# Last shared-expert unit: PE transpose of the hidden activations through PSUM in place of the DMA transpose, with a reordered final output tile

A Trainium2 kernel in raw Bass, reviewed for correctness before it was run.

## The reference

~~~python
import numpy as np
import jax
import jax.numpy as jnp
def _softmax(x, axis=-1):
    return jax.nn.softmax(x, axis=axis)
def _gelu(x):
    return jax.nn.gelu(x, approximate=True)
def _silu(x):
    return jax.nn.silu(x)
def _sigmoid(x):
    return jax.nn.sigmoid(x)
def _layernorm(x, axis=-1, eps=1e-05):
    m = jnp.mean(x, axis=axis, keepdims=True)
    v = jnp.var(x, axis=axis, keepdims=True)
    return (x - m) / jnp.sqrt(v + eps)
def _scatter_add(tgt, idx, src, axis=0):
    return tgt.at[idx].add(src)
def _segment_sum(src, seg, n):
    return jax.ops.segment_sum(src, seg, n)
kernel_name = 'mk_xattn_ffn_d1_seqx_r4_061976'
def setup_inputs(seed: int=0):
    np.random.seed(seed)
    _w = jnp.asarray
    def _rec_inputs():
        import jax
        import jax.numpy as jnp
        _rk = jax.random.key(seed)
        x = 7.22e-05 + 1 * jax.random.normal(jax.random.fold_in(_rk, 1), (8, 256, 512), jnp.float32)
        _lenS = 256 - jax.random.randint(jax.random.fold_in(_rk, 7), (8,), 0, max(1, 256 // 4) + 1, jnp.int32)
        _lenS2 = 256 - jax.random.randint(jax.random.fold_in(_rk, 8), (8,), 0, max(1, 256 // 4) + 1, jnp.int32)
        _ctx_2048P = jax.random.normal(jax.random.fold_in(_rk, 11), (8, 16, 512), jnp.float32)
        _ctx_2048c = jax.random.dirichlet(jax.random.fold_in(_rk, 511), 0.3 * jnp.ones((16,), jnp.float32), (8, 256))
        _ctx_2048t = jnp.einsum('bsk,bkd->bsd', _ctx_2048c, _ctx_2048P)
        _ctx_2048t = _ctx_2048t * jax.lax.rsqrt(jnp.mean(jnp.square(_ctx_2048t)) + 1e-12) * 0.953939
        ctx_2048 = 4.13588e-05 + 0.999923 * (_ctx_2048t + 0.3 * jax.random.normal(jax.random.fold_in(_rk, 611), (8, 256, 512), jnp.float32))
        return (x, ctx_2048)
    x, ctx_2048 = _rec_inputs()
    def _L0_xattn_setup():
        import jax, jax.numpy as jnp
        import numpy as np
        import math
        EMBED = 512
        HEADS = 32
        GROUPS = 8
        GROUP_HEADS = HEADS // GROUPS
        HEAD_DIM = EMBED // HEADS
        B, S = (4, 256)
        key = jax.random.key(seed)
        ks = jax.random.split(key, 8)
        sc = 0.02
        return {'q': jax.random.normal(ks[0], (B, S, EMBED), jnp.float32), 'k': jax.random.normal(ks[1], (B, S, EMBED), jnp.float32), 'v': jax.random.normal(ks[2], (B, S, EMBED), jnp.float32), 'Wq': jax.random.normal(ks[3], (EMBED, EMBED), jnp.float32) * sc, 'Wk': jax.random.normal(ks[4], (GROUPS * HEAD_DIM, EMBED), jnp.float32) * sc, 'Wv': jax.random.normal(ks[5], (GROUPS * HEAD_DIM, EMBED), jnp.float32) * sc, 'Wfc': jax.random.normal(ks[6], (EMBED, EMBED), jnp.float32) * sc, 'bfc': jnp.zeros((EMBED,), jnp.float32)}
    _L0_xattn_all = _L0_xattn_setup()
    _L0_xattn_in = {k: v for k, v in _L0_xattn_all.items() if k in ('Wq', 'Wk', 'Wv', 'Wfc', 'bfc')}
    del _L0_xattn_all
    def _L0_ffn_setup():
        import jax, jax.numpy as jnp
        import numpy as np
        N_EXPERTS = 8
        TOP_K = 2
        N_GROUP = 4
        TOPK_GROUP = 2
        ROUTED_SCALE = 1.0
        def _group_limited_topk(scores):
            T, N = scores.shape
            E = N // N_GROUP
            group_scores = scores.reshape(T, N_GROUP, E).max(axis=-1)
            _, gidx = jax.lax.top_k(group_scores, TOPK_GROUP)
            gmask = jax.nn.one_hot(gidx, N_GROUP, dtype=scores.dtype).sum(1)
            smask = jnp.repeat(gmask, E, axis=1)
            masked = jnp.where(smask > 0, scores, jnp.zeros((), scores.dtype))
            topk_w, topk_i = jax.lax.top_k(masked, TOP_K)
            return (topk_w, topk_i)
        key = jax.random.key(seed)
        ks = jax.random.split(key, 8)
        B, S, H, F, FS, N = (2, 256, 512, 352, 704, N_EXPERTS)
        std = jnp.float32(0.02)
        return {'hidden_states': jax.random.normal(ks[0], (B, S, H), jnp.float32), 'gate_weight': jax.random.normal(ks[1], (N, H), jnp.float32) * std, 'gate_w': jax.random.normal(ks[2], (N, F, H), jnp.float32) * std, 'up_w': jax.random.normal(ks[3], (N, F, H), jnp.float32) * std, 'down_w': jax.random.normal(ks[4], (N, H, F), jnp.float32) * std, 'sh_gate_w': jax.random.normal(ks[5], (FS, H), jnp.float32) * std, 'sh_up_w': jax.random.normal(ks[6], (FS, H), jnp.float32) * std, 'sh_down_w': jax.random.normal(ks[7], (H, FS), jnp.float32) * std}
    _L0_ffn_all = _L0_ffn_setup()
    _L0_ffn_in = {k: v for k, v in _L0_ffn_all.items() if k in ('gate_weight', 'gate_w', 'up_w', 'down_w', 'sh_gate_w', 'sh_up_w', 'sh_down_w')}
    del _L0_ffn_all
    return {'x': x, 'ctx_2048': ctx_2048, 'L0_xattn_Wq': _L0_xattn_in['Wq'], 'L0_xattn_Wk': _L0_xattn_in['Wk'], 'L0_xattn_Wv': _L0_xattn_in['Wv'], 'L0_xattn_Wfc': _L0_xattn_in['Wfc'], 'L0_xattn_bfc': _L0_xattn_in['bfc'], 'L0_ffn_gate_weight': _L0_ffn_in['gate_weight'], 'L0_ffn_gate_w': _L0_ffn_in['gate_w'], 'L0_ffn_up_w': _L0_ffn_in['up_w'], 'L0_ffn_down_w': _L0_ffn_in['down_w'], 'L0_ffn_sh_gate_w': _L0_ffn_in['sh_gate_w'], 'L0_ffn_sh_up_w': _L0_ffn_in['sh_up_w'], 'L0_ffn_sh_down_w': _L0_ffn_in['sh_down_w']}
def reference(x, ctx_2048, L0_xattn_Wq, L0_xattn_Wk, L0_xattn_Wv, L0_xattn_Wfc, L0_xattn_bfc, L0_ffn_gate_weight, L0_ffn_gate_w, L0_ffn_up_w, L0_ffn_down_w, L0_ffn_sh_gate_w, L0_ffn_sh_up_w, L0_ffn_sh_down_w):
    import jax
    import jax.numpy as jnp
    def _L0_xattn_ref(q, k, v, Wq, Wk, Wv, Wfc, bfc):
        import jax, jax.numpy as jnp
        import numpy as np
        import math
        EMBED = 512
        HEADS = 32
        GROUPS = 8
        GROUP_HEADS = HEADS // GROUPS
        HEAD_DIM = EMBED // HEADS
        B, S = (4, 256)
        N, S_, _ = q.shape
        qh = (q @ Wq.T).reshape(N, S_, HEADS, HEAD_DIM).transpose(0, 2, 1, 3)
        kh = (k @ Wk.T).reshape(N, S_, GROUPS, HEAD_DIM).transpose(0, 2, 1, 3)
        vh = (v @ Wv.T).reshape(N, S_, GROUPS, HEAD_DIM).transpose(0, 2, 1, 3)
        kh = jnp.repeat(kh, GROUP_HEADS, axis=1)
        vh = jnp.repeat(vh, GROUP_HEADS, axis=1)
        score = jnp.einsum('bhqd,bhkd->bhqk', qh, kh) / math.sqrt(HEAD_DIM)
        attn = jax.nn.softmax(score, axis=-1)
        out = jnp.einsum('bhqk,bhkd->bhqd', attn, vh)
        out = out.transpose(0, 2, 1, 3).reshape(N, S_, EMBED)
        return out @ Wfc.T + bfc
    def _L0_ffn_ref(hidden_states, gate_weight, gate_w, up_w, down_w, sh_gate_w, sh_up_w, sh_down_w):
        import jax, jax.numpy as jnp
        import numpy as np
        N_EXPERTS = 8
        TOP_K = 2
        N_GROUP = 4
        TOPK_GROUP = 2
        ROUTED_SCALE = 1.0
        def _group_limited_topk(scores):
            T, N = scores.shape
            E = N // N_GROUP
            group_scores = scores.reshape(T, N_GROUP, E).max(axis=-1)
            _, gidx = jax.lax.top_k(group_scores, TOPK_GROUP)
            gmask = jax.nn.one_hot(gidx, N_GROUP, dtype=scores.dtype).sum(1)
            smask = jnp.repeat(gmask, E, axis=1)
            masked = jnp.where(smask > 0, scores, jnp.zeros((), scores.dtype))
            topk_w, topk_i = jax.lax.top_k(masked, TOP_K)
            return (topk_w, topk_i)
        B, S, H = hidden_states.shape
        h = hidden_states.reshape(-1, H)
        logits = h.astype(jnp.float32) @ gate_weight.astype(jnp.float32).T
        scores = jax.nn.softmax(logits, axis=-1)
        topk_w, topk_i = _group_limited_topk(scores)
        topk_w = (topk_w * ROUTED_SCALE).astype(h.dtype)
        wmat = (jax.nn.one_hot(topk_i, N_EXPERTS, dtype=topk_w.dtype) * topk_w[..., None]).sum(axis=1)
        g = jnp.einsum('th,nfh->ntf', h, gate_w)
        u = jnp.einsum('th,nfh->ntf', h, up_w)
        e = jnp.einsum('ntf,nhf->nth', jax.nn.silu(g) * u, down_w)
        routed = jnp.einsum('nth,tn->th', e, wmat)
        sg = h @ sh_gate_w.T
        su = h @ sh_up_w.T
        shared = jax.nn.silu(sg) * su @ sh_down_w.T
        return (routed + shared).reshape(B, S, H)
    x = x + _L0_xattn_ref(_layernorm(x, axis=-1), ctx_2048, ctx_2048, L0_xattn_Wq, L0_xattn_Wk, L0_xattn_Wv, L0_xattn_Wfc, L0_xattn_bfc)
    x = x + _L0_ffn_ref(_layernorm(x, axis=-1), L0_ffn_gate_weight, L0_ffn_gate_w, L0_ffn_up_w, L0_ffn_down_w, L0_ffn_sh_gate_w, L0_ffn_sh_up_w, L0_ffn_sh_down_w)
    return x
_drawn_inputs = setup_inputs
def setup_inputs(seed=0):
    import zlib
    import numpy as np
    out = dict(_drawn_inputs(seed))
    spreads = {'L0_xattn_bfc': (0.0, 0.1)}
    factors = {'L0_xattn_Wq': 7.54,
     'L0_xattn_Wk': 7.594,
     'L0_ffn_gate_weight': 5.648,
     'L0_ffn_gate_w': 4.899,
     'L0_ffn_up_w': 4.799,
     'L0_ffn_down_w': 4.803,
     'L0_ffn_sh_gate_w': 4.299,
     'L0_ffn_sh_up_w': 4.216,
     'L0_ffn_sh_down_w': 4.208}
    for name, (base, spread) in spreads.items():
        noise = np.random.default_rng([zlib.crc32(name.encode()), seed]).standard_normal(out[name].shape)
        drawn = base * np.exp(spread * noise) if base else spread * noise
        out[name] = jnp.asarray(drawn.astype(out[name].dtype))
    for name, factor in factors.items():
        out[name] = (out[name] * factor).astype(out[name].dtype)
    return out
~~~

## The kernel before

This version passed the check below.

Parts that the change does not touch are left out, as marked.

~~~python
from contextlib import ExitStack
import concourse.bass as bass
from concourse import mybir
F32 = mybir.dt.float32
BF16 = mybir.dt.bfloat16
I32 = mybir.dt.int32
F16 = mybir.dt.float16
ALU = mybir.AluOpType
ACT = mybir.ActivationFunctionType
AX = mybir.AxisListType
P = 128
D = 512
KD = D // P
BATCH, SEQ = 8, 256
T = BATCH * SEQ
TILES = T // P
HEADS, GROUPS, HD = 32, 8, 16
HPG = HEADS // GROUPS
SCALE = HD ** -0.5
EPS = 1e-5
NE, F = 8, 352
SH = 2
FT = [(0, 128), (128, 128), (256, 96)]
GU_W = KD * 2 * F
HALF = GU_W // 2
CUTS = 2 * (NE + SH)
X_SCALE = 1024.0
TOP_EXP = 14
NF = len(FT)
FP = NF * P
DN_W = NF * D
ROOT_BITS = float(0x5F3759DF + (15 << 23))
SLOTS = 2 * T // P + NE - 1
BLOCKS, BT = 4, 512
TPB = BT // P
KQ = 1 + KD
PARTS_Q = (0, 0, 1)
PARTS_K = (0, 1, 0)
STACK = len(PARTS_Q) * HD
ROWS = STACK + 2
SIDES, SIDE = 2, P // 2
MG, HH, UB = 2, 2, BT // SEQ
UG = MG * UB
UNITS = BLOCKS * KD
NM = 2 * SIDES * MG * HH * UB
XT_BANKS = (6, 7, 1, 2)
Q_BANKS = ((1, 2, 3, 4),) * 3 + ((2, 3, 4, 2),)
ONE = 2.0 ** 15
Q_CUT = 2.0 ** -20
K_TOP = 11
FILLS = 4
VW = 32
FREE = 16
HELD = 5
CUTS_P2 = CUTS - 2 * HELD
EARLY = TILES // 2
CUT_W = 8
PA, PB, PC = SH * EARLY, SLOTS, SH * (TILES - EARLY)
def build(nc, x, ctxT, wqT, wkvT, wfcT, bfc, gwT, wgu, wdn, out):
    def dram(name, shape, dt=F32):
        return nc.dram_tensor(name, shape, dt, kind="Internal").ap()
# ... lines 62 to 74 left out
    with ExitStack() as ctx:
        def sb(name, shape, dt=F32):
            return ctx.enter_context(nc.sbuf_tensor("sb_" + name, shape, dt))
        def sem(name):
            return ctx.enter_context(nc.semaphore(name))
        psum = ctx.enter_context(nc.psum_tensor("psum", [P, 8 * 512], F32))
# ... lines 81 to 200 left out
        WQ = BLOCKS
# ... lines 202 to 204 left out
        MXT = 2 * P
        res_in, x2_sb, xn2_sb = [row(0), row(1)], [row(2), row(3)], [row(4), row(5)]
        lnT = [row(6), row(7)]
        xb_sb = lnT
        ln16 = [zero_row[:].bitcast(F16), ln16_sb[:].bitcast(F16)]
        w_max_rows = row(6)[0:NE + SH, 0:P]
        tok_in, xT, mid, late = [row(0), row(1)], [row(2), row(3)], [row(4), row(5)], [row(6), row(7)]
        slot_in = late
        first_xT = [a.bitcast(F16) for a in a_in]
        xT = [x.bitcast(F16) for x in xT]
        late_xT = [x.bitcast(F16) for x in tok_in]
        gather_1, gather_2, res_out = [[words((4 * j + q) * D, D) for q in range(4)] for j in range(3)]
        cmp_a = rows[:, 4 * D:6 * D]
        cmp_b = rows[:, 6 * D:8 * D]
        h_sb = [sb(f"h{i}", [P, FP]) for i in range(2)]
        h16 = [h[:].bitcast(F16).rearrange("p (s f) -> p s f", s=2) for h in h_sb]
        silu_out = [h[:].rearrange("p (s f) -> p s f", s=2)[:, :, 0:F // 2] for h in h_sb]
        def two_parts(bank_):
            return bank_[:, 0:F].rearrange("p (s f) -> p s f", s=2)
        hT = [sb(f"hT{i}", [P, 2, NF, P], F16) for i in range(2)]
        route = sb("route", [P, 3, TILES, NE])
        logits, score, pos = route[:, 0], route[:, 1], route[:, 2]
        tile_inv = route[:].rearrange("p a t e -> p (a t e)")[:, 0:(SLOTS + 1) * NE]
        wsel = sb("wsel", [P, TILES, NE])
        sel = sb("sel", [P, TILES, NE])
        run_a = sb("run_a", [P, TILES, NE])
        run_b = sb("run_b", [P, TILES, NE])
        t_tile = sb("t_tile", [P, 4, TILES])
        gmax = sb("gmax", [P, TILES, NE // 2])
        grank = sb("grank", [P, TILES, NE // 2])
        cnt = sb("cnt", [P, 6, NE])
        slot_e = sb("slot_e", [P, 1, SLOTS + 1])
        run_c = t_tile[:, 3, :]
        tile_cmp = sb("tile_cmp", [P, (SLOTS + 1) * NE])
        w1 = sb("w1", [P, TILES])
        w2 = sb("w2", [P, TILES])
        p_i = sb("p_i", [P, 2, TILES], I32)
        p1_i, p2_i = p_i[:, 0, :], p_i[:, 1, :]
        spare = ones[:]
        lane_iota, tok_id = spare[:, 0:P // 2].bitcast(F16), spare[:, P // 2:P // 2 + TILES]
        slot_tok = sb("slot_tok", [P, SLOTS], I32)
        reverse = sb("reverse", [P, NE])
        lane_i = grank[:].rearrange("p t g -> p (t g)")[:, 0:2 * TILES].bitcast(I32)
        slot_lane = gmax[:].rearrange("p t g -> p (t g)")[:, 0:2 * TILES]
# ... lines 249 to 301 left out
        soft_in, soft_exp, sel_done, pre_ready, slots_done, offs_done = (
            sem("soft_in"), sem("soft_exp"), sem("sel_done"), sem("pre_ready"), sem("slots_done"), sem("offs_done"))
        wq_ld, NM_SEEN = nm_in[0:2], (16, 16, 0, 0)
        wq_squared, SOFT_SEEN = soft_in, 2
        iotas, hot_ready, table_ready, toks_done = sem("iotas"), sem("hot_ready"), sem("table_ready"), sem("toks_done")
        dn_ld_last, FC_SEEN = w_fc, 48
        x2_ld, sx_ld, MAX_SEEN = max_ld[0:2], max_ld[2:4], 16 * CUTS // 4
        base_st = [sem(f"base_st{s}") for s in range(2)]
        g_ready, u_ready, sil_done = sem("g_ready"), sem("u_ready"), sem("sil_done")
        dn_done, y_evac = sem("dn_done"), sem("y_evac")
        slot_ld = [sem(f"slot_ld{s}") for s in range(2)]
        xt_ready, xt_evac = sem("xt_ready"), sem("xt_evac")
        y_st = [sem(f"y_st{s}") for s in range(2)]
        lx_ld, LX_SEEN = c_ld, (16, 32)
        cx2_ld, CX2_SEEN = c_first, 32
        gat_ld = [sem(f"gat_ld{q}") for q in range(4)]
        out_done = sem("out_done")
        out_st, OUT_SEEN = x_ld + [w_q], (32, 16, 16, 0)
        B0, C0 = PA, PA + PB
        GU_BANKS = [(0, 1), (2, 3)]
        Y_BANKS = [4, 5]
        XT_BANK = 7
        TOTAL = PA + PB + PC
        def shared_inv(c):
            return w_inv[:, NE + c:NE + c + 1]
        block = ctx.enter_context(nc.Block())
        @block.sync
        def _(sp):
            def load_ctx(n):
                s = n % 2
                if n >= 2:
                    sp.wait_ge(v_ready, n - 1)
                if n == 0:
                    for k in range(KD):
                        sp.dma_start(wkv_sb[:, k, :], wkvT[:, k, :]).then_inc(c_first[k], 16)
                        sp.dma_start(cxT[s][:, k, :], ctxT[n, :, k, :]).then_inc(c_first[k], 16)
                else:
                    sp.dma_start(cxT[s], ctxT[n]).then_inc(c_ld[s], 16)
            def load_x_block(n):
                if n >= 3:
                    sp.wait_ge(xT_ready, TPB * (n - 2))
                sp.dma_start(x_in[n % 3], x_blocks[n]).then_inc(x_ld[n % 3], 16)
            def load_half(h):
# ... lines 345 to 373 left out
            def load_unit(n, m):
                for side in range(SIDES):
                    for i in range(len(PARTS_Q)):
                        at = SIDE * side + HD * i
                        sp.dma_start(
                            q_st[m][at:at + HD].rearrange("d g h t -> d (g h t)"),
                            q_parts[PARTS_Q[i], m, bass.ds(n, 1)]
                            .rearrange("o (d a x) t -> (o a) d (x t)", d=HD, a=SIDES)[side]).then_inc(st_ld[m], 16)
                        sp.dma_start(
                            k_st[m][at:at + HD].rearrange("d g t -> d (g t)"),
# ... lines 384 to 452 left out
            load_res_rows(0, 1)
            def tile_of(dram_tiles, t):
                return dram_tiles[bass.ds(t, 1)].rearrange("o p d -> (o p) d")
            def store_lnT(t, s):
                sp.wait_ge(ln16_done, t + 1)
                sp.dma_start(tile_of(xnT_dram, t), ln16[s]).then_inc(lnt_stored[s], 16)
            def store_x2(t, s):
                sp.wait_ge(x2_done, t + 1)
                sp.dma_start(tile_of(x2_dram, t), x2_sb[s]).then_inc(x2_stored[s], 16)
            def store_xn2(t, s):
                sp.wait_ge(ln2_done, t + 1)
                sp.dma_start(tile_of(xn2_dram, t), xn2_sb[s]).then_inc(xn2_stored[s], 16)
            for t in range(2):
                sp.wait_ge(ota_ready, t + 2)
# ... lines 467 to 478 left out
            LAST_PAIR = TILES // 2 - 2
# ... lines 480 to 497 left out
            def load_shared(t, s):
                sp.dma_start(xT[s], tile_of(xnT_dram, t)).then_inc(sx_ld[s], 16)
            def load_res_x2(t, s):
                sp.dma_start(tok_in[s], tile_of(x2_dram, t)).then_inc(x2_ld[s], 16)
            def store_base(t, s):
                sp.wait_ge(y_evac, 2 * t + 2)
                sp.dma_start(tile_of(x2_dram, t), tok_in[s]).then_inc(base_st[s], 16)
            for t in range(2):
                load_res_x2(t, t)
                load_shared(t + 2, t)
            def h_rows(w):
                s = w % 2
                sp.wait_ge(h_cut, w + 1)
                if w >= 2:
                    sp.wait_ge(dn_done, w - 1)
                sp.dma_start(hT[s][:].rearrange("p a j t -> p (a j) t"), h_sb[s][:].bitcast(F16),
                             transpose=True).then_inc(hT_ld[s], 16)
# ... lines 515 to 541 left out
            def load_late(m, s):
                sp.dma_start(late_xT[s], tile_of(xnT_dram, m + EARLY)).then_inc(lx_ld[s], 16)
            def store_slots(n, s):
                sp.wait_ge(y_evac, B0 + 1 + n)
                sp.dma_start(tile_of(slot_y_tiles, n), mid[s]).then_inc(y_st[s], 16)
            def load_res(t, q):
                sp.dma_start(res_out[q], tile_of(x2_dram, t)).then_inc(cx2_ld[q], 16)
            def store_out(t, done, q):
                sp.wait_ge(out_done, done + 1)
                sp.dma_start(tile_of(out_tiles, t), gather_2[q]).then_inc(out_st[q], 16)
            for w in range(B0, C0):
                if w == B0:
# ... lines 554 to 557 left out
                if w == B0 + 2:
                    for s in range(2):
                        sp.wait_ge(base_st[s], 16 * EARLY // 2)
                        load_late(s, s)
                if w >= B0 + 2:
                    store_slots(w - B0 - 2, w % 2)
            def store_pair(m, side):
                store_out(m + side * EARLY, 2 * m + side, 2 * (m % 2) + side)
            def load_pair(m, side):
                load_res(m + side * EARLY, 2 * (m % 2) + side)
            for w in range(C0, TOTAL):
                m, c = (w - C0) // 2, (w - C0) % 2
                if c == 0 and m >= 2:
                    store_pair(m - 2, 1)
                    load_pair(m, 1)
                if c == 1 and m + 2 < EARLY:
                    sp.wait_ge(u_ready, w + 1)
                    load_late(m + 2, m % 2)
                if c == 1 and m >= 1:
                    store_pair(m - 1, 0)
                    if m + 1 < EARLY:
                        load_pair(m + 1, 0)
                h_rows(w)
                if m == 0:
                    store_slots(w - B0 - 2, w % 2)
                    if c == 1:
                        for first in range(2):
                            for side in range(2):
                                load_pair(first, side)
            store_pair(EARLY - 2, 1)
            for side in range(2):
                store_pair(EARLY - 1, side)
            for q in range(4):
                sp.wait_ge(out_st[q], OUT_SEEN[q] + 16 * EARLY // 2)
        @block.gpsimd
        def _(pool):
            def select(out_, pattern, op, base_, mult_):
                nc.gpsimd.affine_select(out=out_, in_=out_, compare_op=op, fill=0.0, base=base_,
                                        pattern=pattern, channel_multiplier=mult_).then_inc(pstep, 1)
            for s in range(2):
                nc.gpsimd.memset(h_sb[s][:], 0.0)
            nc.gpsimd.memset(zero_row[:], 0.0).then_inc(consts, 1)
            nc.gpsimd.memset(ident[:], 1.0)
            nc.gpsimd.memset(tri[:], 1.0)
            nc.gpsimd.memset(lower[:], 1.0)
            nc.gpsimd.memset(ones[:], 1.0).then_inc(pstep, 1)
            pool.wait_ge(pstep, 1)
            select(ident[:], [[-1, P]], ALU.is_equal, 0, 1)
            select(tri[:], [[1, P]], ALU.is_gt, 0, -1)
            select(lower[:], [[1, NE // 2], [-1, NE // 2]], ALU.is_gt, 0, 0)
            nc.gpsimd.iota(iota_f[:], [[1, SLOTS + 1]], base=0, channel_multiplier=0,
                           allow_small_or_imprecise_dtypes=True).then_inc(pstep, 1)
            pool.wait_ge(pstep, 5)
# ... lines 611 to 617 left out
            for s in range(4):
                for side in range(SIDES):
                    nc.gpsimd.memset(k_st[s][SIDE * side + SIDE // 2:SIDE * (side + 1)], ONE).then_inc(kones, 1)
            pool.wait_ge(kones, 4 * SIDES)
            for n in range(2, BLOCKS):
# ... lines 623 to 710 left out
            def gather_slot(m):
                if m >= 2:
                    pool.wait_ge(xt_ready, m - 1)
                nc.gpsimd.indirect_dma_start(
                    out=slot_in[m % 2], out_offset=None, in_=xn2_rows,
# ... lines 716 to 723 left out
            for q in range(2 * EARLY):
                t, buf = q // 2 + q % 2 * EARLY, q % 4
                if q >= 4:
                    pool.wait_ge(out_st[buf], OUT_SEEN[buf] + 16 * (q // 4))
                elif q > 0:
                    pool.wait_ge(u_ready, C0 + 2 + q)
                for to, idx in ((gather_1[buf], p1_i), (gather_2[buf], p2_i)):
                    nc.gpsimd.indirect_dma_start(
                        out=to, out_offset=None, in_=slot_y,
                        in_offset=bass.IndirectOffsetOnAxis(ap=idx[:, t:t + 1], axis=0)).then_inc(gat_ld[buf], 16)
        @block.scalar
        def _(act):
# ... lines 736 to 779 left out
            SQUARES = ((1, 1, 1, 1, 1), (2, 2, 0, 1, 0), (2, 1, 1, 1, 0), (2, 1, 1, 1, 0))
# ... lines 781 to 812 left out
            def attn_out(G):
                act.wait_ge(pv_ready, G + 1)
                if G >= 4:
                    act.wait_ge(ot_ready, G // 2 - 1)
                nc.scalar.copy(o_raw[G % 4], bank[6][:, 0:SEQ]).then_inc(pv_evac, 1)
            for G in range(UNITS * UG):
                n = G // (UG * KD)
# ... lines 820 to 829 left out
            def ot_evac(t, s):
                act.wait_ge(ota_ready, t + 1)
                nc.scalar.copy(oT[s], bank[s][:].rearrange("p (k t) -> p k t", k=KD)).then_inc(ota_evac, 1)
            def lnt_out(t, s, stored):
                act.wait_ge(lnt_ready, t + 1)
                act.wait_ge(lnt_stored[s], stored * 16 + FREE)
                nc.scalar.activation(ln16[s][:, 0:D], bank[4 + s][:], ACT.Copy, scale=X_SCALE)
                nc.scalar.copy(lnT[s], bank[4 + s][:]).then_inc(lnt_evac, 1)
            def gate_out(t, s):
                act.wait_ge(gate_ready, t + 1)
                nc.scalar.copy(logits[:, bass.ds(t, 1), :], bank[6 + s][:, 0:NE].unsqueeze(1)).then_inc(gate_evac, 1)
            def std2(t):
                act.wait_ge(var_done, t + (BLOCKS + 1))
# ... lines 843 to 881 left out
            def hidden_high(w, par):
                act.wait_ge(h_factor, w + 1)
                nc.scalar.activation(h16[par][:, 0, 0:F], bank[GU_BANKS[par][1]][:, 0:F], ACT.Copy,
                                     scale=h_scale[:, par:par + 1]).then_inc(h_high, 1)
            def cut_down(e):
                if e == 0:
# ... lines 888 to 903 left out
            silu(0, 0, 0, shared_inv(0))
            gate_out(TILES - 2, 0)
            square(0, 0)
            hidden_high(0, 0)
            lnt_out(TILES - 1, 1, TILES // 2 - 1)
            silu(1, 1, 0, shared_inv(1))
            gate_out(TILES - 1, 1)
            square(1, 1)
            hidden_high(1, 1)
            act.wait_ge(soft_in, 1 + SOFT_SEEN)
            nc.scalar.activation(score, score, ACT.Exp).then_inc(soft_exp, 1)
            assert TOTAL % 2 == 1 and B0 % 2 == 0 and C0 % 2 == 1
            for w in range(2, B0):
                unit(w, w % 2, w // 2, shared_inv(w % 2), None if w < CUT_W else lambda: cut_down(w - CUT_W))
            with act.Fori(B0 // 2, C0 // 2) as i:
                for par in range(2):
                    unit(i * 2 + par, par, i, inv_now[:, par, 0:1])
            unit(C0 - 1, 0, C0 // 2, inv_now[:, 0, 0:1])
            with act.Fori(C0 // 2, (TOTAL - 1) // 2) as i:
                for par in range(2):
                    unit(i * 2 + (par + 1), 1 - par, i + par, shared_inv(par))
        @block.tensor
        def _(pe):
            def project_k(n):
                if n > 0:
                    pe.wait_ge(rest_done, n * KQ + 1)
                    pe.wait_ge(c_ld[n % 2], 16 * ((n + 1) // 2))
                for k in range(KD):
                    if n == 0:
                        pe.wait_ge(c_first[k], 32)
                    mm = nc.tensor.matmul(bank[0], wkv_sb[:, k, 0:P], cxT[n % 2][:, k, :], start=(k == 0), stop=(k == KD - 1))
                mm.then_inc(kq_ready, 1)
            def project_v(n, a):
                for k in range(KD):
                    mm = nc.tensor.matmul(bank[5][:, a * P:(a + 1) * P], cxT[n % 2][:, k, a * P:(a + 1) * P],
                                          wkv_sb[:, k, P:2 * P], start=(k == 0), stop=(k == KD - 1))
                if a == TPB - 1:
                    mm.then_inc(v_ready, 1)
            def project_q(n, m, between=None):
                if n > 0:
                    pe.wait_ge(rest_done, n * KQ + Q_BANKS[n][m] + 1)
                else:
                    pe.wait_ge(wq_low, m + 1)
# ... lines 947 to 952 left out
                for k in range(KD):
# ... lines 954 to 956 left out
                    if k == KD - 1:
                        mm.then_inc(kq_ready, 1)
                    if between is not None and k % 2 == 1:
                        between(k // 2)
            def top_transpose(c, at):
                nc.tensor.transpose(at[0:1, 0:P], kq_max[:, c:c + 1], ident[:]).then_inc(kq_t, 1)
            def top_back(i, at):
                pe.wait_ge(kq_row_done, i + 1)
                nc.tensor.transpose(at[:, P:P + 1], kq_row[i % 2], ident[0:1, 0:1]).then_inc(kq_tt, 1)
            def max_fill(v, s, j, qt, banks=(0, 2)):
                two = banks[0] != banks[1]
# ... lines 968 to 970 left out
                for side in reversed(range(SIDES)):
                    for h in range(HH):
                        lo, hi = SIDE * side, SIDE * side + STACK
                        mm = nc.tensor.matmul(bank[banks[qt] + side][:, h * SEQ:(h + 1) * SEQ],
                                              q_st[s][lo:hi, g, h, b * SEQ + qt * P:b * SEQ + (qt + 1) * P],
                                              k_st[s][lo:hi, g, b * SEQ:(b + 1) * SEQ], start=True, stop=True,
                                              tile_position=(lo, 0))
                mm.then_inc(max_ready, 1)
            def unit_ready(v, s, n):
                pe.wait_ge(st_ld[s], (n + 1) * (16 * 2 * SIDES * len(PARTS_Q)))
            def max_transpose(v, par, to):
                pe.wait_ge(max_done, v * (2 * UG) + 2 * UG)
                nc.tensor.transpose(bank[to][0:NM, MXT:MXT + P], mx[par], ident[:]).then_inc(mxt_ready, 1)
            def x_transpose(n, a):
                if n < 2:
# ... lines 986 to 990 left out
                for k in range(KD):
                    tr = nc.tensor.transpose(bank[XT_BANKS[a]][:, k * P:(k + 1) * P],
                                             x_in[n % 3][:, a, k * P:(k + 1) * P], ident[:])
                tr.then_inc(xT_ready, 1)
            for n in range(BLOCKS):
                last = n == BLOCKS - 1
# ... lines 997 to 1043 left out
            def pv_part(G, kt):
# ... lines 1045 to 1054 left out
                if kt == 1:
                    mm.then_inc(pv_ready, 1)
            def pair_transpose(G):
                pe.wait_ge(pv_evac, G + 2)
# ... lines 1059 to 1064 left out
                for b in range(UB):
                    for qt in range(2):
                        tr = nc.tensor.transpose(bank[7][:, (2 * b + qt) * P:(2 * b + qt + 1) * P],
                                                 o_raw[(G + b) % 4][:, qt * P:(qt + 1) * P], ident[:])
                tr.then_inc(ot_ready, 1)
            pe.wait_ge(rest_done, KQ * BLOCKS + 1)
            unit_ready(2, 2, 0)
# ... lines 1072 to 1113 left out
            LAST = UNITS * UG - 1
# ... lines 1115 to 1150 left out
            for t in range(2):
                ot_transpose(t + 1, (t + 1) % 2, (t + 1) // 2)
                out_project(t, t)
                if t == 0:
                    pe.wait_ge(dn_max_done, NE + SH)
                    nc.tensor.transpose(bank[5][0:NE + SH, 0:P], dn_max[:], ident[:]).then_inc(w_max_t, 1)
                else:
                    pe.wait_ge(w_max_b, 2)
                    nc.tensor.transpose(bank[5][:, P:P + NE + SH], w_max_rows,
                                        ident[0:NE + SH, 0:NE + SH]).then_inc(w_max_tt, 1)
            for t in range(2, 4):
                if t == 3:
# ... lines 1163 to 1180 left out
            def gate_up(w, par, x_T, gu):
                if not (isinstance(w, int) and w < 2):
                    pe.wait_ge(h_cut, w - 1)
                for which, ready in ((0, g_ready), (1, u_ready)):
                    for k in range(KD):
                        for n, (xp, wp) in enumerate(((0, 0), (0, 1), (1, 0))):
                            mm = nc.tensor.matmul(bank[GU_BANKS[par][which]][:, 0:F],
                                                  x_T[:, xp * D + k * P:xp * D + (k + 1) * P], gu(wp, k, which),
                                                  start=(k == 0 and n == 0), stop=(k == KD - 1 and n == 2))
                    mm.then_inc(ready, 1)
            def down(w, par, n, dn):
                pe.wait_ge(hT_ld[par], n * 16 + 16)
                if not (isinstance(w, int) and w < 2):
                    pe.wait_ge(y_evac, w - 1)
                for j in range(NF):
                    for n, (hp, wp) in enumerate(((0, 0), (0, 1), (1, 0))):
                        mm = nc.tensor.matmul(bank[Y_BANKS[par]][:], hT[par][:, hp, j, :], dn(wp, j),
                                              start=(j == 0 and n == 0), stop=(j == NF - 1 and n == 2))
                mm.then_inc(dn_done, 1)
            def shared_gu(c):
                def columns(part, k, which):
                    at = 2 * (SHGU0 + c * GU_W) + part * GU_W + (2 * k + which) * F
                    return weights16[:, at:at + F]
                return columns
            def shared_dn(c):
                return lambda part, j: dn_place(NE + c, part)[:, j * D:(j + 1) * D]
            def routed_gu(m):
# ... lines 1208 to 1234 left out
            def count_tokens():
                pe.wait_ge(sel_done, 1)
                flat = sel[:].rearrange("p t e -> p (t e)")
                nc.tensor.matmul(bank[XT_BANK][:, 0:P], tri[:], flat, start=True, stop=True)
                nc.tensor.matmul(bank[XT_BANK][:, P:2 * P], ones[:], flat, start=True, stop=True).then_inc(pre_ready, 1)
            def fill_table():
                pe.wait_ge(hot_ready, 1)
                for n in range(2 * TILES):
                    mm = nc.tensor.matmul(bank[XT_BANK][:, 2 * P:2 * P + SLOTS], lane_hot[:, n, :],
                                          block_tok[n // TILES][:, n % TILES, :], start=(n == 0), stop=(n == 2 * TILES - 1))
                mm.then_inc(table_ready, 1)
            def early_tile(t, s, n, first=None, second=None):
                early_up(t, s, n, 0)
# ... lines 1248 to 1259 left out
            def slot_transpose(m, s, n):
# ... lines 1261 to 1263 left out
                for k in range(KD):
                    tr = nc.tensor.transpose(bank[XT_BANK][:, k * P:(k + 1) * P], slot_in[s][:, k * P:(k + 1) * P],
                                             ident[:])
                tr.then_inc(xt_ready, 1)
            def slot_up(m, s):
                pe.wait_ge(xt_evac, m + 1)
# ... lines 1270 to 1292 left out
            def late_up(m, s, n, c):
                if c == 0:
                    pe.wait_ge(lx_ld[s], n * 16 + (16 + LX_SEEN[s]))
                gate_up(m * 2 + (C0 + c), (C0 + c) % 2, late_xT[s], shared_gu(c))
            def late_down(m, c):
                down(m * 2 + (C0 + c), (C0 + c) % 2, m + (C0 + c) // 2, shared_dn(c))
            late_up(0, 0, 0, 0)
            slot_down(SLOTS - 2, 1, (SLOTS - 2) // 2)
            late_up(0, 0, 0, 1)
            slot_down(SLOTS - 1, 0, (SLOTS - 1) // 2)
            late_up(1, 1, 0, 0)
            late_down(0, 0)
            late_up(1, 1, 0, 1)
            late_down(0, 1)
            with pe.Fori(1, (TILES - EARLY) // 2) as i:
                for r in range(2):
                    m = i * 2 + r
                    late_up(m, r, i, 0)
                    late_down(m - 1, 0)
                    late_up(m, r, i, 1)
                    late_down(m - 1, 1)
            for c in range(2):
                late_down(TILES - EARLY - 1, c)
        @block.vector
        def _(dve):
            def chain(start):
                count = [0]
                def link(ins):
                    count[0] += 1
                    ins.then_inc(step, 1)
                    dve.wait_ge(step, start + count[0])
                link.count = count
                return link
            def newton(link, n, r):
                v, sd, a, b = var_e[:, 0:n], std[:, 0:n], rs_a[:, 0:n], rs_b[:, 0:n]
                link(nc.vector.reciprocal(a, sd))
                if n == 1:
                    link(nc.vector.tensor_scalar(b, a, a, v, ALU.mult, ALU.mult))
                else:
                    link(nc.vector.tensor_tensor(b, a, a, ALU.mult))
                    link(nc.vector.tensor_tensor(b, b, v, ALU.mult))
                link(nc.vector.tensor_scalar(b, b, -0.5, 1.5, ALU.mult, ALU.add))
                if n == 1:
                    link(nc.vector.tensor_scalar(r, a, b, None, ALU.mult))
# ... lines 1337 to 1609 left out
            GR = NE // 2
# ... lines 1611 to 1733 left out
            def early_sum(w):
# ... lines 1735 to 1737 left out
                else:
                    dve.wait_ge(y_evac, w)
                add_down(w, c, w % 4, tok_in[t % 2])
            def early_low(w):
# ... lines 1742 to 1816 left out
            def slot_evac(m, s):
                dve.wait_ge(xt_ready, m + 1)
                dve.wait_ge(u_ready, B0 - 2 if isinstance(m, int) and m == 0 else m + (B0 - 1))
                nc.vector.tensor_scalar(xT[s][:, 0:D], bank[XT_BANK][:], X_SCALE, None, ALU.mult).then_inc(xt_first, 1)
# ... lines 1821 to 1824 left out
            def slot_result(m, s, n):
                dve.wait_ge(dn_done, m + (B0 + 1))
                dve.wait_ge(y_factor, m + (B0 + 1))
                dve.wait_ge(y_st[s], n * 16 + FREE)
                nc.vector.tensor_scalar(mid[s], bank[Y_BANKS[s]][:], y_scale[:, s:s + 1], None, ALU.mult).then_inc(y_evac, 1)
            def slot_unit(m, s):
                hidden(m + B0, s, inv_now[:, s, 0:1])
# ... lines 1832 to 1862 left out
            def early_out(m, q, n, base_):
                dve.wait_ge(cx2_ld[q], n * 16 + (16 + CX2_SEEN))
                dve.wait_ge(gat_ld[q], n * 32 + 32)
                dve_link = chain(base_)
                dve_link(nc.vector.scalar_tensor_tensor(res_out[q], gather_1[q], w1[:, bass.ds(m, 1)], res_out[q],
                                                        ALU.mult, ALU.add))
                nc.vector.scalar_tensor_tensor(gather_2[q], gather_2[q], w2[:, bass.ds(m, 1)], res_out[q],
                                               ALU.mult, ALU.add).then_inc(out_done, 1)
            def late_sum(m, c, q, n):
                if c == 0:
                    dve.wait_ge(cx2_ld[q], n * 16 + (16 + CX2_SEEN))
                else:
                    dve.wait_ge(y_evac, m * 2 + (C0 + 1))
                add_down(m * 2 + (C0 + c), (C0 + c) % 2, (C0 + c) % 2, res_out[q])
            def late_out(m, q, n, base_):
                dve.wait_ge(y_evac, m * 2 + (C0 + 2))
                dve.wait_ge(gat_ld[q], n * 32 + 32)
                dve_link = chain(base_)
                dve_link(nc.vector.scalar_tensor_tensor(res_out[q], gather_1[q], w1[:, bass.ds(m + EARLY, 1)],
                                                        res_out[q], ALU.mult, ALU.add))
                nc.vector.scalar_tensor_tensor(gather_2[q], gather_2[q], w2[:, bass.ds(m + EARLY, 1)], res_out[q],
                                               ALU.mult, ALU.add).then_inc(out_done, 1)
            def late_unit(m, c):
                hidden(m * 2 + (C0 + c), (C0 + c) % 2, shared_inv(c))
                hidden_factor(m * 2 + (C0 + c), (C0 + c) % 2)
            def late_low(m, c):
                hidden_low(m * 2 + (C0 + c), (C0 + c) % 2)
            def late_factor(m, c):
                par = (C0 + c) % 2
                down_factor(m * 2 + (C0 + c), par, shared_dn_inv(c), par, m * 2 + (C0 + c - 1))
            token_weights()
            links4 = links + LN2_STEPS * TILES + route_link.count[0]
            for c in range(2):
                m = SLOTS - 2 + c
                late_unit(0, c)
                late_low(0, c)
                slot_result(m, m % 2, m // 2)
                late_factor(0, c)
            late_unit(1, 0)
            late_low(1, 0)
            late_sum(0, 0, 1, 0)
            late_factor(1, 0)
            late_unit(1, 1)
            early_out(0, 0, 0, links4)
            late_low(1, 1)
            late_sum(0, 1, 1, 0)
            late_factor(1, 1)
            with dve.Fori(1, (TILES - EARLY) // 2) as i:
                for r in range(2):
                    m = i * 2 + r
                    last, n = 2 * (1 - r), i + r - 1
                    late_unit(m, 0)
                    late_out(m - 2, 2 * r + 1, i - 1, (m - 2) * 2 + (links4 + 1))
                    late_low(m, 0)
                    late_sum(m - 1, 0, last + 1, n)
                    late_factor(m, 0)
                    late_unit(m, 1)
                    early_out(m - 1, last, n, (m - 1) * 2 + links4)
                    late_low(m, 1)
                    late_sum(m - 1, 1, last + 1, n)
                    late_factor(m, 1)
            m = TILES - EARLY - 1
            q, n = 2 * (m % 2), m // 2
            late_out(m - 1, 2 * ((m - 1) % 2) + 1, (m - 1) // 2, (m - 1) * 2 + links4 + 1)
            early_out(m, q, n, m * 2 + links4)
            late_sum(m, 0, q + 1, n)
            late_sum(m, 1, q + 1, n)
            late_out(m, q + 1, n, m * 2 + links4 + 1)
def _inputs(x, ctx, Wq, Wk, Wv, Wfc, bfc, gate, gate_w, up_w, down_w, sh_gate, sh_up, sh_down):
    import numpy as np
    def contraction_first(w):
        return np.ascontiguousarray(w.T.reshape(KD, P, -1).transpose(1, 0, 2))
    def dims_first(w):
        return np.ascontiguousarray(w.reshape(GROUPS, HD, D).transpose(1, 0, 2).reshape(-1, D))
    def sides_first(w):
        return np.ascontiguousarray(w.reshape(KD, MG, SIDES, HH, HD, D).transpose(0, 4, 2, 1, 3, 5).reshape(-1, D))
    ctxT = np.ascontiguousarray(ctx.reshape(T, D).T.reshape(KD, P, BLOCKS, BT).transpose(2, 1, 0, 3))
    gates = np.concatenate([gate_w, sh_gate.reshape(SH, F, D)])
    ups = np.concatenate([up_w, sh_up.reshape(SH, F, D)])
    gu = np.stack([gates, ups], 1)
    gu = gu.reshape(NE + SH, 2, F, KD, P).transpose(0, 4, 3, 1, 2).reshape(NE + SH, P, GU_W)
    downs = np.concatenate([down_w, sh_down.reshape(D, SH, F).transpose(1, 0, 2)]).transpose(0, 2, 1)
    padded = np.zeros((NE + SH, FP, D), np.float32)
    padded[:, 0:F] = downs
    dn = padded.reshape(NE + SH, NF, P, D).transpose(0, 2, 1, 3).reshape(NE + SH, P, DN_W)
    return {
        "x": np.ascontiguousarray(x.reshape(T, D)), "ctxT": ctxT, "wqT": contraction_first(sides_first(Wq)),
        "wkvT": np.ascontiguousarray(np.concatenate([contraction_first(dims_first(Wk)), contraction_first(Wv)], 2)),
        "wfcT": contraction_first(Wfc), "bfc": np.ascontiguousarray(bfc), "gwT": contraction_first(gate),
        "wgu": np.ascontiguousarray(gu), "wdn": np.ascontiguousarray(dn),
    }
def kernel(x, ctx_2048, L0_xattn_Wq, L0_xattn_Wk, L0_xattn_Wv, L0_xattn_Wfc, L0_xattn_bfc, L0_ffn_gate_weight,
# ... lines 1955 to 1963 left out
    args = [nc.dram_tensor(k, v.shape, mybir.dt.from_np(v.dtype), kind="ExternalInput").ap() for k, v in arrays.items()]
    out = nc.dram_tensor("out", (T, D), F32, kind="ExternalOutput").ap()
# ... lines 1966 to 1969 left out
~~~

## The change

The tail of the kernel waits on a DMA transpose of the last unit's hidden rows, then on the down projection, and only then combines the final token tile. This version transposes the last hidden rows on the tensor engine into a free PSUM bank, using an fp16 identity kept in the no longer needed `tri` tile. The scalar engine evacuates the high half and the vector engine the low half into `hT[0]`. The final tile's two gathered expert rows are now added before the shared results, so that only one short add and the store follow the last matmul.

~~~diff
--- before.py
+++ after.py
@@ -223,8 +223,9 @@
             return bank_[:, 0:F].rearrange("p (s f) -> p s f", s=2)
         hT = [sb(f"hT{i}", [P, 2, NF, P], F16) for i in range(2)]
         route = sb("route", [P, 3, TILES, NE])
         logits, score, pos = route[:, 0], route[:, 1], route[:, 2]
+        ident16 = tri[:].bitcast(F16)[:, 0:P]
         tile_inv = route[:].rearrange("p a t e -> p (a t e)")[:, 0:(SLOTS + 1) * NE]
         wsel = sb("wsel", [P, TILES, NE])
         sel = sb("sel", [P, TILES, NE])
         run_a = sb("run_a", [P, TILES, NE])
@@ -319,8 +320,9 @@
         out_st, OUT_SEEN = x_ld + [w_q], (32, 16, 16, 0)
         B0, C0 = PA, PA + PB
         GU_BANKS = [(0, 1), (2, 3)]
         Y_BANKS = [4, 5]
+        last_hT = bank[6].bitcast(F16)[:, 0:2 * FP].rearrange("p (a j t) -> p a j t", a=2, j=NF)
         XT_BANK = 7
         TOTAL = PA + PB + PC
         def shared_inv(c):
             return w_inv[:, NE + c:NE + c + 1]
@@ -576,18 +578,21 @@
                 if c == 1 and m >= 1:
                     store_pair(m - 1, 0)
                     if m + 1 < EARLY:
                         load_pair(m + 1, 0)
-                h_rows(w)
+                if w < TOTAL - 1:
+                    h_rows(w)
                 if m == 0:
                     store_slots(w - B0 - 2, w % 2)
                     if c == 1:
                         for first in range(2):
                             for side in range(2):
                                 load_pair(first, side)
             store_pair(EARLY - 2, 1)
-            for side in range(2):
-                store_pair(EARLY - 1, side)
+            store_pair(EARLY - 1, 0)
+            q = 2 * ((EARLY - 1) % 2) + 1
+            sp.wait_ge(y_evac, TOTAL)
+            sp.dma_start(tile_of(out_tiles, TILES - 1), gather_2[q]).then_inc(out_st[q], 16)
             for q in range(4):
                 sp.wait_ge(out_st[q], OUT_SEEN[q] + 16 * EARLY // 2)
         @block.gpsimd
         def _(pool):
@@ -921,8 +926,11 @@
             unit(C0 - 1, 0, C0 // 2, inv_now[:, 0, 0:1])
             with act.Fori(C0 // 2, (TOTAL - 1) // 2) as i:
                 for par in range(2):
                     unit(i * 2 + (par + 1), 1 - par, i + par, shared_inv(par))
+            act.wait_ge(dn_done, TOTAL - 2)
+            act.wait_ge(xt_ready, SLOTS + 1)
+            nc.scalar.copy(hT[0][:, 0, :, :], last_hT[:, 0, :, :]).then_inc(h_high, 1)
         @block.tensor
         def _(pe):
             def project_k(n):
                 if n > 0:
@@ -1310,10 +1318,22 @@
                     late_up(m, r, i, 0)
                     late_down(m - 1, 0)
                     late_up(m, r, i, 1)
                     late_down(m - 1, 1)
-            for c in range(2):
-                late_down(TILES - EARLY - 1, c)
+            late_down(TILES - EARLY - 1, 0)
+            pe.wait_ge(h_cut, TOTAL)
+            for a in range(2):
+                for j in range(NF):
+                    tr = nc.tensor.transpose(last_hT[:, a, j, :], h16[0][:, a, j * P:(j + 1) * P], ident16)
+            tr.then_inc(xt_ready, 1)
+            pe.wait_ge(h_high, TOTAL + 1)
+            pe.wait_ge(h_cut, TOTAL + 1)
+            pe.wait_ge(y_evac, TOTAL - 2)
+            for j in range(NF):
+                for n, (hp, wp) in enumerate(((0, 0), (0, 1), (1, 0))):
+                    mm = nc.tensor.matmul(bank[Y_BANKS[0]][:], hT[0][:, hp, j, :], shared_dn(1)(wp, j),
+                                          start=(j == 0 and n == 0), stop=(j == NF - 1 and n == 2))
+            mm.then_inc(dn_done, 1)
         @block.vector
         def _(dve):
             def chain(start):
                 count = [0]
@@ -1890,8 +1910,9 @@
             def late_factor(m, c):
                 par = (C0 + c) % 2
                 down_factor(m * 2 + (C0 + c), par, shared_dn_inv(c), par, m * 2 + (C0 + c - 1))
             token_weights()
+            nc.vector.tensor_copy(ident16, ident[:])
             links4 = links + LN2_STEPS * TILES + route_link.count[0]
             for c in range(2):
                 m = SLOTS - 2 + c
                 late_unit(0, c)
@@ -1922,13 +1943,23 @@
                     late_sum(m - 1, 1, last + 1, n)
                     late_factor(m, 1)
             m = TILES - EARLY - 1
             q, n = 2 * (m % 2), m // 2
+            dve.wait_ge(xt_ready, SLOTS + 1)
+            nc.vector.tensor_copy(hT[0][:, 1, :, :], last_hT[:, 1, :, :]).then_inc(h_cut, 1)
             late_out(m - 1, 2 * ((m - 1) % 2) + 1, (m - 1) // 2, (m - 1) * 2 + links4 + 1)
             early_out(m, q, n, m * 2 + links4)
-            late_sum(m, 0, q + 1, n)
-            late_sum(m, 1, q + 1, n)
-            late_out(m, q + 1, n, m * 2 + links4 + 1)
+            dve.wait_ge(cx2_ld[q + 1], n * 16 + (16 + CX2_SEEN))
+            dve.wait_ge(gat_ld[q + 1], n * 32 + 32)
+            link = chain(links4 + m * 2 + 1)
+            link(nc.vector.scalar_tensor_tensor(res_out[q + 1], gather_1[q + 1], w1[:, TILES - 1:TILES], res_out[q + 1],
+                                                ALU.mult, ALU.add))
+            link(nc.vector.scalar_tensor_tensor(gather_2[q + 1], gather_2[q + 1], w2[:, TILES - 1:TILES], res_out[q + 1],
+                                                ALU.mult, ALU.add))
+            for c in range(2):
+                if c == 1:
+                    dve.wait_ge(y_evac, TOTAL - 1)
+                add_down(TOTAL - 2 + c, (C0 + c) % 2, (C0 + c) % 2, gather_2[q + 1])
 def _inputs(x, ctx, Wq, Wk, Wv, Wfc, bfc, gate, gate_w, up_w, down_w, sh_gate, sh_up, sh_down):
     import numpy as np
     def contraction_first(w):
         return np.ascontiguousarray(w.T.reshape(KD, P, -1).transpose(1, 0, 2))
~~~

## The check

The check is the build for the chip, then a run in the instruction-level simulator with its race detector on. The run must end, and the outputs must be finite and agree with the reference within bounds. The ways it can end:

A. it passes
B. a data race: two accesses to the same memory (SBUF, PSUM or DRAM) that nothing orders, a PSUM bank conflict among them
C. a semaphore race: a wait that different increments can meet, or an increment or clear that is not ordered with a wait and can change what the wait sees
D. deadlock or hang: instructions wait on each other for ever, whether the build finds the cycle, the simulator stops, or the run times out
E. NaN or inf turns up in an output or on the way
F. wrong values: finite, but they differ from the reference by more than the check allows
G. a read of memory that was never written or still holds another tile's data, or an access out of bounds
H. the build refuses the kernel: no space, an operand or instruction that the hardware rules do not allow, or a check of the builder such as low-precision accumulation
I. the chip stops the program with an error

## The review, before the run

Numbers used: `EARLY` = 8, `SLOTS` = 39, `B0` = 16, `C0` = 55, `TOTAL` = 71. The last unit is w = 70 with parity 0, so it uses `h16[0]`, `hT[0]` and bank 4.

**Least trusted: bank 6 during evacuation.** `last_hT` lies wholly in `bank[6]`. Its 768 fp16 values per partition are 1536 bytes, inside one 2 KiB bank.
- Both readers wake on the same PE increment. ACT does `act.wait_ge(xt_ready, SLOTS + 1)` and then copies `last_hT[:, 0, :, :]`. DVE does `dve.wait_ge(xt_ready, SLOTS + 1)` and then copies `last_hT[:, 1, :, :]`.
- ACT's extra wait, `dn_done >= 69`, is already met, because PE issues its transposes after down(69). Nothing orders ACT's read against DVE's.
- Each copy covers all 128 partitions and 384 elements, so the two overlap in the same bank and in every quadrant.
- The columns are disjoint and both accesses are reads, so no byte conflicts. The Trainium skill's PSUM page nevertheless counts ScalarE-read against VectorE-read on one bank and quadrant as a collision, even at disjoint columns.
- The visible older code has no such pair. `lnt_out` makes both its reads on ACT, and `hidden_high` waits for `h_factor` from DVE. Separate banks, or a wait between the two copies, would remove the conflict. The one open question is whether the detector counts two reads.

**Semaphore counts.**
- `xt_ready`: 39 slot transposes, then one increment gives 40, which is `SLOTS + 1`. Safe.
- `h_cut`: 71 from the units. PE waits for 71 before transposing. DVE's copy makes 72, and PE waits for `TOTAL + 1` = 72. Safe.
- `h_high`: ACT covers units 0 to 70 once each, giving 71. The new copy makes 72. Safe.
- `y_evac >= 69` before bank 4 is rewritten means unit 68 has been evacuated. Safe.
- `dn_done` reaches 71 with the last matmul group, as `add_down(70)` should need.
- `step`: `late_out(6)` ends at `links4 + 14` and `early_out(7)` at `links4 + 15`. The new chain starts at `links4 + 15` and waits for 16 and 17. Safe.
- `gat_ld[3]`: four gather pairs give 128, equal to `n * 32 + 32` with n = 3. `cx2_ld[3]` matches the loads likewise.
- `out_st[3]` still gets its fourth store, so the final wait is met. The missing last `out_done` increment has no waiter.

**Deadlock.** The DVE wait for `xt_ready` needs down(69). That needs `h_rows(69)` and `y_evac >= 68`, both earlier than the wait. `h_cut` = 71 also precedes it. SP's remaining stores wait on DVE only. No cycle.

**Buffer reuse.**
- `hT[0]`: down(68) precedes the transposes in PE order, and PE waited for the unit-68 DMA. Safe.
- `h16[0]`: DVE's low part follows ACT's high part, and PE waits for `h_cut`. The padding columns 352 to 383 stay zero from the first memset.
- `ident16` overwrites half of `tri`. The visible reader, `count_tokens`, finishes long before `token_weights()`. The write reaches PE through later `h_cut` increments.
- Earlier bank 6 use, `gate_out`, precedes the transposes through ACT, DVE and PE in turn.
- `gather_2[3]`: both chain links are waited on before `add_down`. The c = 1 add waits for `y_evac >= 70`, and the store waits for `y_evac >= 71`. Safe.

**Shapes, dtypes, numerics.** Transpose input, identity and output are all fp16, with unit step and 4-byte-aligned runs. The `(a j t)` layout matches the `(a j)` layout of the DMA transpose. The fp16 copies are exact. The final tile only changes its order of fp32 additions. All six blocks are written before any read.

Chances: A 0.33, B 0.57, C 0.01, D 0.02, E 0.01, F 0.02, G 0.01, H 0.02, I 0.01.
Forecast: B

## The result

The version failed with a data race.

~~~text
PsumBankConflict: PSUM bank conflict (core 0): DVE READ(psum) and the earlier Activation READ(psum) both use PSUM bank 6, partitions 0-31, and nothing orders them: the earlier instruction is Activation instruction #712 and engine DVE is only synchronized with Activation instructions through #711. Two engines may not access one 2048-byte PSUM bank within the same 32-partition quadrant at the same time, reads included and whether or not their bytes overlap (here partitions 0-127 on Activation and 0-127 on DVE): the bank is one single-ported RAM per partition and the hardware does not arbitrate. On trn2 the NEFF runs to completion and NRT reports TRAINIUM_NC_ERROR_TYPE_PSUM_COLLISION (NRT_EXEC_COMPLETED_WITH_ERR, code 1004), a colliding read can return corrupted data and a colliding Activation or DVE write is mostly dropped; measured for every pairing of a PE write, an Activation read or write and a DVE read or write in one block, clean across quadrants and across banks. Order the two with a semaphore wait, or put them on different banks. (neuron-cc's scheduler fences such pairs, in a pass concourse does not run; Tile serializes the accesses to each PSUM bank.)
Prior Instruction I-2906 : ACT TensorCopy wait:S[xt_ready]>=40 out=[dt.float16@sb_hT0_set:[[768, 128], [1, 384]]] in=[dt.float16@psum_set+6144:[[8192, 128], [1, 384]]]  update:S[h_high]++1
Current Instruction I-9699 : DVE TensorCopy wait:S[xt_ready]>=40 out=[dt.float16@sb_hT0_set+384:[[768, 128], [1, 384]]] in=[dt.float16@psum_set+6528:[[8192, 128], [1, 384]]]  update:S[h_cut]++1
~~~

## The repair

A later version passed the same check. Against the failing version:

~~~diff
--- before.py
+++ after.py
@@ -315,19 +315,19 @@
         y_st = [sem(f"y_st{s}") for s in range(2)]
         lx_ld, LX_SEEN = c_ld, (16, 32)
         cx2_ld, CX2_SEEN = c_first, 32
         gat_ld = [sem(f"gat_ld{q}") for q in range(4)]
         out_done = sem("out_done")
         out_st, OUT_SEEN = x_ld + [w_q], (32, 16, 16, 0)
         B0, C0 = PA, PA + PB
         GU_BANKS = [(0, 1), (2, 3)]
         Y_BANKS = [4, 5]
-        last_hT = bank[6].bitcast(F16)[:, 0:2 * FP].rearrange("p (a j t) -> p a j t", a=2, j=NF)
+        last_hT = [bank[6 + a].bitcast(F16)[:, 0:FP].rearrange("p (j t) -> p j t", j=NF) for a in range(2)]
         XT_BANK = 7
         TOTAL = PA + PB + PC
         def shared_inv(c):
             return w_inv[:, NE + c:NE + c + 1]
         block = ctx.enter_context(nc.Block())
         @block.sync
         def _(sp):
             def load_ctx(n):
                 s = n % 2
@@ -923,19 +923,19 @@
             with act.Fori(B0 // 2, C0 // 2) as i:
                 for par in range(2):
                     unit(i * 2 + par, par, i, inv_now[:, par, 0:1])
             unit(C0 - 1, 0, C0 // 2, inv_now[:, 0, 0:1])
             with act.Fori(C0 // 2, (TOTAL - 1) // 2) as i:
                 for par in range(2):
                     unit(i * 2 + (par + 1), 1 - par, i + par, shared_inv(par))
             act.wait_ge(dn_done, TOTAL - 2)
             act.wait_ge(xt_ready, SLOTS + 1)
-            nc.scalar.copy(hT[0][:, 0, :, :], last_hT[:, 0, :, :]).then_inc(h_high, 1)
+            nc.scalar.copy(hT[0][:, 0, :, :], last_hT[0]).then_inc(h_high, 1)
         @block.tensor
         def _(pe):
             def project_k(n):
                 if n > 0:
                     pe.wait_ge(rest_done, n * KQ + 1)
                     pe.wait_ge(c_ld[n % 2], 16 * ((n + 1) // 2))
                 for k in range(KD):
                     if n == 0:
                         pe.wait_ge(c_first[k], 32)
@@ -1317,19 +1317,19 @@
                     m = i * 2 + r
                     late_up(m, r, i, 0)
                     late_down(m - 1, 0)
                     late_up(m, r, i, 1)
                     late_down(m - 1, 1)
             late_down(TILES - EARLY - 1, 0)
             pe.wait_ge(h_cut, TOTAL)
             for a in range(2):
                 for j in range(NF):
-                    tr = nc.tensor.transpose(last_hT[:, a, j, :], h16[0][:, a, j * P:(j + 1) * P], ident16)
+                    tr = nc.tensor.transpose(last_hT[a][:, j, :], h16[0][:, a, j * P:(j + 1) * P], ident16)
             tr.then_inc(xt_ready, 1)
             pe.wait_ge(h_high, TOTAL + 1)
             pe.wait_ge(h_cut, TOTAL + 1)
             pe.wait_ge(y_evac, TOTAL - 2)
             for j in range(NF):
                 for n, (hp, wp) in enumerate(((0, 0), (0, 1), (1, 0))):
                     mm = nc.tensor.matmul(bank[Y_BANKS[0]][:], hT[0][:, hp, j, :], shared_dn(1)(wp, j),
                                           start=(j == 0 and n == 0), stop=(j == NF - 1 and n == 2))
             mm.then_inc(dn_done, 1)
@@ -1939,19 +1939,19 @@
                     late_factor(m, 0)
                     late_unit(m, 1)
                     early_out(m - 1, last, n, (m - 1) * 2 + links4)
                     late_low(m, 1)
                     late_sum(m - 1, 1, last + 1, n)
                     late_factor(m, 1)
             m = TILES - EARLY - 1
             q, n = 2 * (m % 2), m // 2
             dve.wait_ge(xt_ready, SLOTS + 1)
-            nc.vector.tensor_copy(hT[0][:, 1, :, :], last_hT[:, 1, :, :]).then_inc(h_cut, 1)
+            nc.vector.tensor_copy(hT[0][:, 1, :, :], last_hT[1]).then_inc(h_cut, 1)
             late_out(m - 1, 2 * ((m - 1) % 2) + 1, (m - 1) // 2, (m - 1) * 2 + links4 + 1)
             early_out(m, q, n, m * 2 + links4)
             dve.wait_ge(cx2_ld[q + 1], n * 16 + (16 + CX2_SEEN))
             dve.wait_ge(gat_ld[q + 1], n * 32 + 32)
             link = chain(links4 + m * 2 + 1)
             link(nc.vector.scalar_tensor_tensor(res_out[q + 1], gather_1[q + 1], w1[:, TILES - 1:TILES], res_out[q + 1],
                                                 ALU.mult, ALU.add))
             link(nc.vector.scalar_tensor_tensor(gather_2[q + 1], gather_2[q + 1], w2[:, TILES - 1:TILES], res_out[q + 1],
                                                 ALU.mult, ALU.add))
~~~

## Which parts matter

Each of these was run through the same check:

- only the part of the repair at lines 932 to 932 (from `nc.scalar.copy(hT[0][:, 0, :, :], last_hT[:, 0, :, :]).then_inc(h_high`) of the failing version: was refused by the build ("AssertionError: tensor_copy partition size mismatch: AP[0] has 128 partitions, AP[1] has 2 partitions /   line 1997, in kernel: build(nc, *args, out) /   line 739, in build: @block.scalar")
- only the part of the repair at lines 1326 to 1326 (from `tr = nc.tensor.transpose(last_hT[:, a, j, :], h16[0][:, a, j * P:(j + `) of the failing version: was refused by the build ("AssertionError: matmul output partition dimension mismatch: expected 128 (lhsT free dimension), but got 2 /   line 1997, in kernel: build(nc, *args, out) /   line 933, in build: @block.tensor")
- only the part of the repair at lines 1948 to 1948 (from `nc.vector.tensor_copy(hT[0][:, 1, :, :], last_hT[:, 1, :, :]).then_inc`) of the failing version: was refused by the build ("AssertionError: tensor_copy partition size mismatch: AP[0] has 128 partitions, AP[1] has 2 partitions /   line 1997, in kernel: build(nc, *args, out) /   line 1336, in build: @block.vector")
- the repair without its part at lines 324 to 324 (from `last_hT = bank[6].bitcast(F16)[:, 0:2 * FP].rearrange("p (a j t) -> p `) of the failing version: was refused by the build ("AssertionError: tensor_copy partition size mismatch: AP[0] has 128 partitions, AP[1] has 2 partitions /   line 1997, in kernel: build(nc, *args, out) /   line 739, in build: @block.scalar")

## Why

**The fault.** Two lines read one PSUM bank from two engines, and nothing orders them. The view comes from `last_hT = bank[6].bitcast(F16)[:, 0:2 * FP]`, which holds both halves of the hidden rows. ACT runs `nc.scalar.copy(hT[0][:, 0, :, :], last_hT[:, 0, :, :])`. DVE runs `nc.vector.tensor_copy(hT[0][:, 1, :, :], last_hT[:, 1, :, :])`.

**The addresses.** The message gives the ACT source as `psum_set+6144` and the DVE source as `psum_set+6528`, both in fp16 elements.
- Element 6144 is byte 12288, which is 6 × 2048, the start of bank 6.
- Element 6528 is 384 elements further on, at byte 13056.
- The DVE copy ends at element 6912, byte 13824, before bank 7 begins at byte 14336.

The bytes are disjoint, but the bank is the same. Each copy spans 128 partitions, so all four 32-partition quadrants are shared.

**The order of events.**
1. PE issues six transposes into bank 6, and the last one carries `tr.then_inc(xt_ready, 1)`. This is increment 40, because `SLOTS` is 39.
2. ACT and DVE both wait for `xt_ready` >= 40, as both quoted instructions show, so one increment releases both.
3. ACT's copy increments `h_high`, and DVE's copy increments `h_cut`. Only PE waits for these two increments, with `pe.wait_ge(h_high, TOTAL + 1)` and `pe.wait_ge(h_cut, TOTAL + 1)`. Neither copying engine waits for the other's copy before making its own.

This is what the message states: the ACT copy is instruction #712, and DVE is synchronized with ACT only through #711.

**The repair.** `last_hT` becomes a list of two views, one on `bank[6]` and one on `bank[7]`, each `[:, 0:FP]`. The transposes for `a` = 0 write bank 6 and those for `a` = 1 write bank 7. ACT reads only `last_hT[0]`, and DVE reads only `last_hT[1]`. The two reads may still run together, but never on one bank. That removes the conflict itself and does not merely silence the check. Putting the two on different banks is one of the two remedies the message names.

The line that defines the view carries the change of bank. The other three edits are the new indexing it requires. The runs of single parts were all refused by the build, because the old four-dimensional view and the new list are indexed differently. `last_hT[0]` on the old view drops the partition dimension, which leaves "2 partitions". These runs show that none of the three index edits alone, nor all three together, builds without the line that defines the view. That line without the index edits was not among the runs.

Bank 7 is `XT_BANK`, used earlier by the slot transposes and the routing counts. That it is free by then is shown by the passing run.

**What has nothing to do with it.** These are the same in the failing and the passing version:
- the `ident16` identity;
- the skipped `h_rows` call;
- the new `chain` on the final tile;
- the store that waits for `y_evac`;
- ACT's `act.wait_ge(dn_done, TOTAL - 2)`.

**An alternative, not run.** `dve.wait_ge(h_high, TOTAL + 1)` before the DVE copy would order the two reads, at the price of running them in turn.

**Not settled.** The message reports a missing order. It does not show that the two copies overlapped in time, or that any value came out wrong.

## On a chip

Very likely yes, provided the two copies overlap in time: the Trainium skill's PSUM page reports that ScalarE reads against VectorE reads on one bank and quadrant raised `PSUM_COLLISION` in every execute of its campaign, disjoint columns included, and that colliding reads mostly return wrong data. Wrong data here would enter `hT[0]` and from there the last down projection and the last token tile, while the run would end with status 1004. This kernel itself was not run on a chip, and that campaign used sixteen back-to-back accesses per engine where this code has one copy on each.

## The review in hindsight

The review chose B and named the exact pair. The deciding step was to set the two waits side by side, "Both readers wake on the same PE increment", and then to find that "Nothing orders ACT's read against DVE's". It also worked out that 1536 bytes lie "wholly in `bank[6]`", so the disjoint columns did not excuse the reads. Its first suggested remedy, separate banks, is the one the repair uses.

One real weakness is the doubt it kept: "The one open question is whether the detector counts two reads", with 0.33 left on a pass. The page it had just cited counts reads against reads as a collision, and choice B lists a PSUM bank conflict as a data race. Together these supported a firmer forecast.

The semaphore counts it marked safe in the changed code, among them those of `xt_ready`, `h_cut` and `h_high` and the new chain on `step`, stand unchanged in the version that passed.

## What to carry to other kernels

When one PSUM result is split between ScalarE and VectorE for evacuation, compare banks and 32-partition quadrants, not bytes: two reads of disjoint columns in one bank and quadrant still conflict when nothing orders them. Being released by the same semaphore increment does not order two engines with each other, and a third engine that afterwards waits for both does not order them either. Check that each reader has its own bank, or that one reader waits for the other's completion, and that no other engine uses those banks meanwhile.
